# Reordering of the per-step schedule across PE, ACT and DVE, with a peeled last step and a second home for the layer-1 weight parts

A Trainium2 kernel in raw Bass, reviewed for correctness before it was run.

## The reference

~~~python
import numpy as np
import jax
import jax.numpy as jnp
def _softmax(x, axis=-1):
    return jax.nn.softmax(x, axis=axis)
def _gelu(x):
    return jax.nn.gelu(x, approximate=True)
def _silu(x):
    return jax.nn.silu(x)
def _sigmoid(x):
    return jax.nn.sigmoid(x)
def _layernorm(x, axis=-1, eps=1e-05):
    m = jnp.mean(x, axis=axis, keepdims=True)
    v = jnp.var(x, axis=axis, keepdims=True)
    return (x - m) / jnp.sqrt(v + eps)
def _scatter_add(tgt, idx, src, axis=0):
    return tgt.at[idx].add(src)
def _segment_sum(src, seg, n):
    return jax.ops.segment_sum(src, seg, n)
kernel_name = 'mk_gnn_preln_d2_gnn_r8_53c5c5'
def setup_inputs(seed: int=0):
    np.random.seed(seed)
    _w = jnp.asarray
    def _rec_inputs():
        import jax
        import jax.numpy as jnp
        _gk = jax.random.key(seed)
        x = -0.000202 + 1 * jax.random.normal(jax.random.fold_in(_gk, 1), (12500, 64), jnp.float32)
        _s = jax.random.randint(jax.random.fold_in(_gk, 2), (200000,), 0, 12500, jnp.int32)
        _d = jax.random.randint(jax.random.fold_in(_gk, 3), (200000,), 0, 12500, jnp.int32)
        _loop = jnp.arange(12500, dtype=jnp.int32)
        src = jnp.concatenate([_s, _d, _loop])
        dst = jnp.concatenate([_d, _s, _loop])
        _o = jnp.argsort(dst, stable=True)
        src = src[_o]
        dst = dst[_o]
        edge_type_65 = jax.random.randint(jax.random.fold_in(_gk, 13), (412500,), 0, 65, jnp.int32)
        return (x, src, dst, edge_type_65)
    x, src, dst, edge_type_65 = _rec_inputs()
    def _L0_gnn_setup():
        import jax, jax.numpy as jnp
        import numpy as np
        N_SRC = 12500
        N_DST = 12500
        N_EDGES = 200000
        D = 64
        key = jax.random.key(seed)
        k1, k2, k3 = jax.random.split(key, 3)
        src_emb = jax.random.normal(k1, (N_SRC, D), dtype=jnp.float32)
        edge_src = jax.random.randint(k2, (N_EDGES,), 0, N_SRC, dtype=jnp.int64)
        edge_dst = jax.random.randint(k3, (N_EDGES,), 0, N_DST, dtype=jnp.int64)
        return {'src_emb': src_emb, 'edge_src': edge_src, 'edge_dst': edge_dst, 'n_dst': N_DST}
    _L0_gnn_all = _L0_gnn_setup()
    _L0_gnn_in = {k: v for k, v in _L0_gnn_all.items() if k in ()}
    del _L0_gnn_all
    def _L1_gnn_setup():
        import jax, jax.numpy as jnp
        import numpy as np
        N, E, D, R, L = (6250, 75000, 64, 65, 2)
        def _rgcn_conv(x, src, dst, edge_type, W_r, W_root, b):
            n, d = x.shape
            r = W_r.shape[0]
            seg = dst * r + edge_type
            msg = x[src]
            agg = jax.ops.segment_sum(msg, seg, num_segments=n * r).reshape(n, r, d)
            cnt = jax.ops.segment_sum(jnp.ones((msg.shape[0],), x.dtype), seg, num_segments=n * r).reshape(n, r, 1)
            mean = agg / jnp.maximum(cnt, 1.0)
            out = jnp.einsum('nrd,rdk->nk', mean, W_r)
            return out + x @ W_root + b
        key = jax.random.key(seed)
        ks = jax.random.split(key, 10)
        x = jax.random.normal(ks[0], (N, D), dtype=jnp.float32)
        edge_index = jax.random.randint(ks[1], (2, E), 0, N, dtype=jnp.int64)
        edge_type = jax.random.randint(ks[2], (E,), 0, R, dtype=jnp.int64)
        s = 1.0 / np.sqrt(D)
        W = jax.random.normal(ks[3], (L, R, D, D), dtype=jnp.float32) * s
        root = jax.random.normal(ks[4], (L, D, D), dtype=jnp.float32) * s
        bias = jax.random.normal(ks[5], (L, D), dtype=jnp.float32) * 0.01
        res_W = jax.random.normal(ks[6], (L, D, D), dtype=jnp.float32) * s
        res_b = jax.random.normal(ks[7], (L, D), dtype=jnp.float32) * 0.01
        return {'x': x, 'edge_index': edge_index, 'edge_type': edge_type, 'W': W, 'root': root, 'bias': bias, 'res_W': res_W, 'res_b': res_b}
    _L1_gnn_all = _L1_gnn_setup()
    _L1_gnn_in = {k: v for k, v in _L1_gnn_all.items() if k in ('W', 'root', 'bias', 'res_W', 'res_b')}
    del _L1_gnn_all
    return {'x': x, 'src': src, 'dst': dst, 'edge_type_65': edge_type_65, 'L1_gnn_W': _L1_gnn_in['W'], 'L1_gnn_root': _L1_gnn_in['root'], 'L1_gnn_bias': _L1_gnn_in['bias'], 'L1_gnn_res_W': _L1_gnn_in['res_W'], 'L1_gnn_res_b': _L1_gnn_in['res_b']}
def reference(x, src, dst, edge_type_65, L1_gnn_W, L1_gnn_root, L1_gnn_bias, L1_gnn_res_W, L1_gnn_res_b):
    import jax
    import jax.numpy as jnp
    def _L0_gnn_ref(src_emb, edge_src, edge_dst, n_dst):
        import jax, jax.numpy as jnp
        import numpy as np
        N_SRC = 12500
        N_DST = 12500
        N_EDGES = 200000
        D = 64
        n_src = src_emb.shape[0]
        ones = jnp.ones(edge_src.shape[0], dtype=src_emb.dtype)
        out_deg = jax.ops.segment_sum(ones, edge_src, num_segments=n_src)
        in_deg = jax.ops.segment_sum(ones, edge_dst, num_segments=n_dst)
        src_norm = jnp.clip(out_deg, 1.0) ** (-0.5)
        dst_norm = jnp.clip(in_deg, 1.0) ** (-0.5)
        h_src = src_emb * src_norm[:, None]
        msgs = h_src[edge_src]
        agg = jax.ops.segment_sum(msgs, edge_dst, num_segments=n_dst)
        return agg * dst_norm[:, None]
    def _L1_gnn_ref(x, edge_index, edge_type, W, root, bias, res_W, res_b):
        import jax, jax.numpy as jnp
        import numpy as np
        N, E, D, R, L = (6250, 75000, 64, 65, 2)
        def _rgcn_conv(x, src, dst, edge_type, W_r, W_root, b):
            n, d = x.shape
            r = W_r.shape[0]
            seg = dst * r + edge_type
            msg = x[src]
            agg = jax.ops.segment_sum(msg, seg, num_segments=n * r).reshape(n, r, d)
            cnt = jax.ops.segment_sum(jnp.ones((msg.shape[0],), x.dtype), seg, num_segments=n * r).reshape(n, r, 1)
            mean = agg / jnp.maximum(cnt, 1.0)
            out = jnp.einsum('nrd,rdk->nk', mean, W_r)
            return out + x @ W_root + b
        src, dst = (edge_index[0], edge_index[1])
        h = x
        for l in range(W.shape[0]):
            conv = _rgcn_conv(h, src, dst, edge_type, W[l], root[l], bias[l])
            conv = jax.nn.relu(conv)
            res = jax.nn.relu(h @ res_W[l] + res_b[l])
            h = conv + res
        return h
    edge_index = jnp.stack([src, dst])
    h = jnp.maximum(_layernorm(x, axis=-1), 0.0)
    x = x + _L0_gnn_ref(h, src, dst, 12500)
    h = jnp.maximum(_layernorm(x, axis=-1), 0.0)
    x = x + _L1_gnn_ref(h, edge_index, edge_type_65, L1_gnn_W, L1_gnn_root, L1_gnn_bias, L1_gnn_res_W, L1_gnn_res_b)
    return x
_drawn_inputs = setup_inputs
def setup_inputs(seed=0):
    import zlib
    import numpy as np
    out = dict(_drawn_inputs(seed))
    spreads = {}
    factors = {'L1_gnn_bias': 8.0, 'L1_gnn_res_b': 23.448}
    for name, (base, spread) in spreads.items():
        noise = np.random.default_rng([zlib.crc32(name.encode()), seed]).standard_normal(out[name].shape)
        drawn = base * np.exp(spread * noise) if base else spread * noise
        out[name] = jnp.asarray(drawn.astype(out[name].dtype))
    for name, factor in factors.items():
        out[name] = (out[name] * factor).astype(out[name].dtype)
    return out
~~~

## The kernel before

This version passed the check below.

Parts that the change does not touch are left out, as marked.

~~~python
import concourse.bass as bass
from concourse import mybir
from contextlib import ExitStack
P = 128
class Chain:
    def __init__(self, eng, sem):
        self.eng, self.sem, self.n, self.base = eng, sem, 0, 0
    def __call__(self, ins, wait_alone=None):
        self.n += 1
        ins.then_inc(self.sem, 1)
        if wait_alone:
            wait_alone(self.eng, self.sem, self.base + self.n)
        else:
            self.eng.wait_ge(self.sem, self.base + self.n)
    def enter(self, i, per):
        self.before, self.per = self.n, per
        self.base, self.n = i * per + self.before, 0
    def leave(self, rounds):
        assert self.n == self.per, (self.n, self.per)
        self.base, self.n = 0, self.before + rounds * self.per
def column_of(t, T):
    return (2 * t + 1) * P // (2 * T)
def gnn_kernel(nc, N, E, R, D, x, src, dst, etype, W, root, bias, res_W, res_b,
               tile_base, iota_row, part_col, ident_in, step_diff, out):
    f32, bf16, i32 = mybir.dt.float32, mybir.dt.bfloat16, mybir.dt.int32
    ALU, ACT, AX = mybir.AluOpType, mybir.ActivationFunctionType, mybir.AxisListType
    NB = -(-N // P)
    S = NB
    NBK = S + 2
    OFF = P + P // 2
    T = -(-E // (P * S))
    J = 3
    K = T // J
    SIGNS = 4
    ET = S * T
    FULL = E // P
    REST = E - FULL * P
    CH = -(-(ET + T) // P)
    ETP = CH * P
    RUN = P + 1
    RX = R + 2
    YW = RX * D
    BANK = 512
    YC = -(-YW // BANK)
    SG = 3
    YG = -(-YC // SG)
    EPS = 1e-5
    KR = K + 2
    KS = K - 3
    assert T == J * K and S % 2 == 0 and NBK * P * RX < 1 << 24
    ctx = ExitStack()
    with ctx:
        def sb(name, shape, dt):
            return ctx.enter_context(nc.sbuf_tensor(name, shape, dt))
        def pb(name):
            return ctx.enter_context(nc.psum_tensor(name, [P, BANK], f32))
        def sem(name):
            return ctx.enter_context(nc.semaphore(name))
        h0_table = nc.dram_tensor("h0_table", [NBK * P, D], f32, kind="Internal").ap()
        y_table = [nc.dram_tensor(f"y_table{l}", [NBK * P * RX, D], f32, kind="Internal").ap()
                   for l in range(2)]
        key_row = nc.dram_tensor("key_row", [1 + ETP, P], f32, kind="Internal").ap()
        dump = nc.dram_tensor("dump", [P, 2, 16], f32, kind="Internal").ap()
        y_rows = [t.rearrange("(n r) d -> n (r d)", r=RX) for t in y_table]
        x_sb = sb("x_sb", [P, NBK, D], f32)
        src_i = sb("src_i", [P, ETP], i32)
        pair_i = sb("pair_i", [P, ETP], i32)
        dst_rel = sb("dst_rel", [P, ETP], f32)
        key_col = sb("key_col", [P, ETP], f32)
        w_sb = sb("w_sb", [P, ETP], f32)
        scr = sb("scr", [P, max(2 * ETP, NBK * (D + 1), J * KR * P + KS * 3 * P // 2)], f32)
        rows = sb("rows", [P, J, K, D + 1], f32)
        onehot = sb("onehot", [P, 2, K, P], f32)
        w_raw = sb("w_raw", [P, YW], f32)
        ystage = sb("ystage", [P, 2, SG * BANK], f32)
        w_parts = sb("w_parts", [P, 3, YW], bf16)
        agg_t = sb("agg_t", [P, 2, 2 * P], f32)
        brow = sb("brow", [1, 3 * D], f32)
        ones = sb("ones", [1, P], f32)
        idx_st = sb("idx_st", [P, J, K], i32)
        same_more = sb("same_more", [P, 3, 3 * P], bf16)
        iota = sb("iota", [P, 2 * P], bf16)
        iota_f = sb("iota_f", [P, 2 * P], f32)
# ... lines 84 to 97 left out
        flag = sb("flag", [1, 1], i32)
        edge_cnt = sb("edge_cnt", [P, K], f32)
        agg = sb("agg", [P, D], f32)
        stats = sb("stats", [P, 6], f32)
        mv = sb("mv", [P, 2], f32)
        col = sb("col", [P, 4], f32)
        tick = sb("tick", [P, 6], f32)
        nrm = sb("nrm", [P, 4, NBK], f32)
        def flat(t):
            return t[:, :, :].rearrange("p a b -> p (a b)") if len(t.shape) == 3 \
                else t[:, :, :, :].rearrange("p a b c -> p (a b c)")
        w_scr = flat(w_parts).bitcast(f32)
        raw = {"src": w_scr[:, 0:ETP].bitcast(i32), "type": w_sb[:, :].bitcast(i32),
               "dst": scr[:, 0:ETP].bitcast(i32),
               "next": pair_i[:, :], "run": key_col[:, :].bitcast(i32)}
        f_src, f_pair, f_dst = w_scr[:, 0:ETP], w_sb[:, :], scr[:, 0:ETP]
        f_rel, f_key = scr[:, ETP:2 * ETP], w_raw[:, 0:ETP]
        f_next, f_run = pair_i[:, :].bitcast(f32), key_col[:, :]
        in_win = flat(rows)[:, 0:ETP // 2].bitcast(bf16)
        ordered = flat(onehot)[:, 0:ETP // 2].bitcast(bf16)
        src_lo = key_col[:, 0:ET].bitcast(bf16).rearrange("p (t b) -> p t b", b=2)
        src_hi = pair_i[:, 0:ET].bitcast(bf16).rearrange("p (t b) -> p t b", b=2)
        src_bits = dst_rel[:, :].bitcast(i32)
        lo_half = w_scr[:, ETP:ETP + ET // K * SIGNS]
        signs_sb = flat(rows)[:, ETP // 2:ETP // 2 + NBK]
# ... lines 123 to 125 left out
        HB = (NBK + 1) // 2
# ... lines 127 to 137 left out
        TILES = FULL + (1 if REST else 0)
        BEYOND = 1 << 23
        FAR = 1 << 22
        sums_table = [None] + [nc.dram_tensor(f"sums_table{l}", [NBK * P, D + 1], f32, kind="Internal").ap()
                               for l in range(3)]
        pair_table = nc.dram_tensor("pair_table", [NB * P * R, 1], f32, kind="Internal").ap()
        sums_ps = [pb(f"sums_ps{i}") for i in range(2)]
        y_ps = [pb(f"y_ps{i}") for i in range(2)]
        t_ps = ctx.enter_context(nc.psum_tensor("t_ps", [P, 2 * BANK], bf16))
# ... lines 147 to 198 left out
        block_read = [sem(f"block_read{l}") for l in range(3)]
        h_ready = [sem(f"h_ready{l}") for l in range(3)]
        hT_done = [sem(f"hT_done{l}") for l in range(2)]
        hT_ready = [sem(f"hT_ready{l}") for l in range(2)]
        y_done = [sem(f"y_done{l}") for l in range(2)]
        y_read = [sem(f"y_read{l}") for l in range(2)]
        y_saved = [[sem(f"y_saved{l}{k}") for k in range(2)] for l in range(2)]
        rr_loaded = [[sem(f"rr_loaded{l}{k}") for k in range(2)] for l in range(3)]
        key_loaded = [sem(f"key_loaded{j}") for j in range(J)]
        key_used = sem("key_used")
        block = ctx.enter_context(nc.Block())
        N_CONST = 5
        LACK = [max(0, min(K, (S - 1) * T + (j + 1) * K - TILES)) for j in range(J)]
        HEAD = P - OFF % P
        XF = (N - HEAD) // P
        XR = N - HEAD - XF * P
        EVAC = 4
        TG = -(-CH // EVAC)
        assert 0 < XR and XF + 3 == NBK
        def y_cols(c):
            return min(BANK, YW - c * BANK)
        def group_cols(g):
            return min(SG * BANK, YW - g * SG * BANK)
        Y_AFTER = ((), (0, 1), range(2, YG))
        def wait_alone(eng, sem, value):
            eng.wait_ge(sem, value)
            eng.sem_inc(passed, 1)
        @block.sync
        def _(sp):
            def load_weights(l):
                wv = w_raw[:, :].rearrange("d (r k) -> d r k", k=D)
                for half in (0, D):
                    sp.dma_start(wv[half:half + D, 0:R, :], W[l].rearrange("r d k -> d r k"))\
                      .then_inc(w_loaded[l], 16)
                    sp.dma_start(wv[half:half + D, R, :], root[l]).then_inc(w_loaded[l], 16)
                    sp.dma_start(wv[half:half + D, R + 1, :], res_W[l]).then_inc(w_loaded[l], 16)
            def load_biases(l):
                sp.dma_start(brow[:, D:2 * D], bias[l:l + 1, :]).then_inc(w_loaded[l], 16)
                sp.dma_start(brow[:, 2 * D:3 * D], res_b[l:l + 1, :]).then_inc(w_loaded[l], 16)
            for to, of in ((iota_f, iota_row), (pcol, part_col), (tbase, tile_base), (ident, ident_in),
                           (diff, step_diff)):
                sp.dma_start(to if to is diff else to[:, :], of).then_inc(loaded["consts"], 16)
            sp.wait_ge(fill, 7)
            for name, of, ahead in (("src", src, 0), ("dst", dst, 0), ("type", etype, 0), ("next", dst, 1),
# ... lines 243 to 260 left out
            sp.dma_start(key_row[1:1 + ETP, :].rearrange("(c p) e -> p c e", p=P),
                         f_key.rearrange("p (c e) -> p c e", e=P)).then_inc(key_saved, 16)
            sp.dma_start(key_row[0:1, :], f_key[P - 1:P, ETP - P:ETP]).then_inc(key_saved, 16)
            sp.wait_ge(h0_ready, 1)
            sp.dma_start(h0_table.rearrange("(b p) d -> p b d", p=P), xc).then_inc(h0_saved, 16)
# ... lines 266 to 272 left out
            def load_rr(l, s, par):
                sp.dma_start(rr[:, par, :], y_rows[l - 1][bass.ds(s * P, P), R * D:YW])\
                  .then_inc(rr_loaded[l][par], 16)
            def save_y(l, s, u, parts=range(YG)):
                for g in parts:
                    slot = (YG * u + g) % 2
# ... lines 279 to 287 left out
            with sp.If(in_windows == 1):
                for l in range(3):
# ... lines 290 to 292 left out
                    if l >= 1:
                        all_y_saved(l - 1)
                        if l == 1:
                            load_biases(1)
                        sp.dma_start(rr[:, 0, :], y_rows[l - 1][0:P, R * D:YW]).then_inc(rr_loaded[l][0], 16)
                    if l == 0:
                        sp.wait_ge(h0_saved, 16)
                        sp.wait_ge(key_saved, 32)
                        for j in range(J):
                            load_keys(j, j)
                        sp.wait_ge(w_ready[0], 1)
                        load_weights(1)
                    with sp.Fori(0, S // 2) as i:
# ... lines 306 to 328 left out
            with sp.Else():
# ... lines 330 to 337 left out
                for kind in range(4):
# ... lines 339 to 357 left out
                    if l >= 1:
                        sp.dma_start(rr[:, 0, :], y_rows[l - 1][0:P, R * D:YW]).then_inc(rr_loaded[l][0], 16)
                    sp.wait_ge(tile_through[kind], TILES + 1)
                    def load_block(s):
                        wait_alone(sp, block_read[l], s + 1)
# ... lines 363 to 394 left out
        def _(pool):
# ... lines 396 to 409 left out
            G = nc.gpsimd
# ... lines 411 to 416 left out
            G.tensor_tensor(in_win, in_win, ordered, ALU.mult).then_inc(win_ready, 1)
            def fold(of, to, scratch):
                w = D // 2
                while w:
# ... lines 421 to 438 left out
            pool.sem_inc(sq_in, 1)
            G.tensor_scalar(xc, xc, 0.0, None, ALU.max).then_inc(rows_centred, 1)
            pool.wait_ge(win_summed, 1)
            pool.memset(flat(rows), 1.0).then_inc(rows_centred, 1)
# ... lines 443 to 445 left out
            with pool.If(in_windows == 1):
                for l in range(3):
# ... lines 448 to 454 left out
                    def gather_group(s, j, tiles):
                        q = s * J + j
                        wait_alone(pool, idx_staged[l], q + 1)
                        wait_alone(pool, agg_done[l], q + 1)
                        for k in range(tiles):
                            pool.indirect_dma_start(
# ... lines 461 to 468 left out
            with pool.Else():
                for kind in range(4):
                    sums, top = (pair_table, NB * P * R - 1) if kind == 0 else (sums_table[kind], NBK * P - 1)
                    def gather(to, table, idx, top=None):
                        more = {} if top is None else {"bounds_check": top, "oob_is_err": False}
                        pool.indirect_dma_start(out=to, out_offset=None, in_=table,
# ... lines 475 to 492 left out
                    if kind:
                        pool.wait_ge(tile_through[kind - 1], TILES + 1)
                    if kind == 1:
                        pool.wait_ge(h0_saved, 16)
                    if kind >= 2:
                        for slot in range(2):
                            pool.wait_ge(y_saved[kind - 2][slot], 16 * ((YG * NBK + 1 - slot) // 2 + 1))
                    with pool.Fori(0, FULL) as t:
                        add_tile(t)
# ... lines 502 to 504 left out
        def _(act):
            def root_of(n, dst_ap, src_ap, **more):
                act.wait_ge(sq_in, n)
                nc.scalar.activation(dst_ap, src_ap, ACT.Sqrt, **more).then_inc(sq_out, 1)
            def turn(a, to):
                for g in range(TG):
                    n = a * TG + g
                    c0, c1 = g * EVAC * P, min(g * EVAC + EVAC, CH) * P
                    act.wait_ge(tr_done, n + 1)
                    nc.scalar.activation(to[:, c0:c1], y_ps[n % 2][:, 0:c1 - c0], ACT.Copy)\
                      .then_inc(tr_read, 1)
            act.wait_ge(fill, 15)
            act.wait_ge(halves_ready, 1)
            turn(1, dst_rel)
            nc.scalar.activation(col[:, 3:4], lo_half[:, 0:1], ACT.Sign)
            with act.Fori(0, ET // K // 2) as i:
                for v in range(2):
                    q = i * 2 + v
                    act.wait_ge(hist_done, q + 1)
                    for a in range(SIGNS):
                        ins = nc.scalar.activation(hist_oh[:, v, K - SIGNS + a, 0:P], iota[:, 0:P], ACT.Sign,
                                                   bias=lo_half[:, bass.ds(q * SIGNS + a, 1)], scale=-1.0)
                    ins.then_inc(signs_ready, 1)
            act.wait_ge(hist_done, ET // K + 4)
            turn(2, key_col)
            turn(3, pair_i)
            root_of(1, nrm[:, 0, :], nrm[:, 0, :], bias=eps[:, :])
            root_of(2, nrm[:, 1, :], nrm[:, 1, :])
            def stage(l, s, j):
                q0 = s * T + j * K
                idx = pair_i if l else src_i
                of = idx[:, j * K:(j + 1) * K] if isinstance(s, int) else idx[:, bass.ds(q0, K)]
                nc.scalar.activation(idx_st[:, j, :], of, ACT.Copy).then_inc(idx_staged[l], 1)
            def read_sums(l, s, par):
                act.wait_ge(agg_done[l], s * J + J)
                act.wait_ge(block_done[l], s + 1)
                nc.scalar.activation(agg_t[0:D + 1, par, :], sums_ps[par][0:D + 1, 0:2 * P], ACT.Copy)\
                  .then_inc(sums_read[l], 1)
            def copy_hT(l, s):
                act.wait_ge(hT_done[l], s + 1 + 1)
                nc.scalar.activation(hT[:, :, :].rearrange("p a n -> p (a n)"), t_ps[:, 0:2 * P], ACT.Copy)\
                  .then_inc(hT_ready[l], 1)
            def emit_y(l, s, u, i, parts=range(YG), copied=False):
                for g in parts:
                    if g == 0 and not copied:
                        copy_hT(l, s)
                    n = YG * u + g
                    act.wait_ge(y_saved[l][n % 2], (i * YG + n // 2 + 1) * 16)
                    for c in range(g * SG, min(g * SG + SG, YC)):
                        act.wait_ge(y_done[l], s * YC + c + 1)
                        o = (c - g * SG) * BANK
                        nc.scalar.activation(ystage[:, n % 2, o:o + y_cols(c)],
                                             y_ps[c % 2][:, 0:y_cols(c)], ACT.Copy).then_inc(y_read[l], 1)
            act.wait_ge(flag_ready, 1)
            in_windows = act.value_load(flag[0:1, 0:1], min_val=0, max_val=1)
            with act.If(in_windows == 1):
                for l in range(3):
                    act.wait_ge(agg_done[l], J)
                    for j in range(J):
                        stage(l, 0, j)
                    nc.scalar.activation(tick[:, l:l + 1], eps[:, :], ACT.Copy).then_inc(sums_read[l], 1)
                    if l < 2:
                        nc.scalar.activation(col[:, 3:4], eps[:, :], ACT.Copy).then_inc(y_read[l], 1)
                    with act.Fori(0, S // 2) as i:
                        for u in range(2):
                            s = i * 2 + u
                            read_sums(l, s, 1 - u)
                            act.wait_ge(agg_done[l], s * J + 1 + J)
                            stage(l, s + 1, 0)
                            if l == 0:
                                root_of(s * 2 + 3, col[:, 1:2], col[:, 0:1])
                                root_of(s * 2 + 4, col[:, 2:3], mv[:, 1:2], bias=eps[:, :])
                            for j in range(1, J):
                                act.wait_ge(agg_done[l], s * J + j + 1 + J)
                                stage(l, s + 1, j)
                                if l < 2:
                                    emit_y(l, s, u, i, Y_AFTER[j])
                    read_sums(l, S, 1)
                    for s in (S, S + 1):
                        if l == 0:
                            root_of(s * 2 + 3, col[:, 1:2], col[:, 0:1])
                            root_of(s * 2 + 4, col[:, 2:3], mv[:, 1:2], bias=eps[:, :])
                        if l < 2 and s == S:
                            copy_hT(l, s)
                    if l < 2:
                        for s in (S, S + 1):
                            emit_y(l, s, s % 2, S // 2, copied=s == S)
            with act.Else():
                for l in range(2):
                    nc.scalar.activation(col[:, 3:4], eps[:, :], ACT.Copy).then_inc(y_read[l], 1)
                    def finish_act(s, u, i):
                        if l == 0:
# ... lines 597 to 605 left out
        def _(pe):
# ... lines 607 to 609 left out
            def turn(a, name, of):
                pe.wait_ge(f_ready[name], 1)
                for g in range(TG):
# ... lines 613 to 618 left out
                    for c in range(g * EVAC, min(g * EVAC + EVAC, CH)):
                        ins = nc.tensor.transpose(y_ps[n % 2][:, (c % EVAC) * P:(c % EVAC + 1) * P],
                                                  of[:, c * P:(c + 1) * P], ident[:, :])
                    ins.then_inc(tr_done, 1)
            turn(0, "src", f_src)
            turn(1, "rel", f_rel)
# ... lines 625 to 627 left out
            with pe.Fori(0, ET // K // 2) as i:
                for v in range(2):
                    pe.wait_ge(hist_ready, i * 2 + v + 1)
                    for k in range(K):
# ... lines 632 to 634 left out
                        ins = nc.tensor.matmul(ps[:, 0:NBK], hist_oh[:, v, k, 0:P],
                                               hist_oh[:, v, k, P:P + NBK], start=False, stop=False)
                    ins.then_inc(hist_done, 1)
            nc.tensor.matmul(signs_ps[:, 0:NBK], zeros[:, 0:P], zeros[:, 0:NBK], start=False, stop=True)\
              .then_inc(hist_done, 1)
            pe.wait_ge(signs_read, 1)
            nc.tensor.matmul(deg_ps[:, 0:NBK], diff, signs_sb, start=False, stop=True).then_inc(hist_done, 1)
            turn(2, "key", f_key)
            turn(3, "pair", f_pair)
            pe.wait_ge(win_ready, 1)
            for c in range(CH):
                ins = nc.tensor.matmul(block_ps[0:1, 0:P], ones_col[:, :], in_win[:, c * P:(c + 1) * P],
                                       start=c == 0, stop=c == CH - 1)
            ins.then_inc(win_summed, 1)
            def transform(l, s, parts=range(YG)):
                if 0 in parts:
                    pe.wait_ge(h_ready[l], s + 1 + 1)
                    for a in range(2):
                        ins = nc.tensor.transpose(t_ps[:, a * P:(a + 1) * P],
                                                  h_parts[:, a, :, :].rearrange("p b d -> p (b d)"), ident_b[:, :])
                    ins.then_inc(hT_done[l], 1)
                    pe.wait_ge(hT_ready[l], s + 1)
                for c in [c for g in parts for c in range(g * SG, min(g * SG + SG, YC))]:
                    pe.wait_ge(y_read[l], s * YC + max(c - 1, 0) + 1)
                    n = y_cols(c)
                    lastc = c == YC - 1
                    for a in range(3):
                        ins = nc.tensor.matmul(y_ps[c % 2][:, 0:n], hT[:, a // 2, :],
                                               w_parts[:, a, c * BANK:c * BANK + n],
                                               start=a == 0, stop=a == 2 and not lastc)
                    if lastc:
                        o = R * D - c * BANK
                        ins = nc.tensor.matmul(y_ps[c % 2][:, o:o + 2 * D], ones[:, :], brow[:, D:3 * D],
                                               start=False, stop=True)
                    ins.then_inc(y_done[l], 1)
            def clear_sums(par, width, start=True, stop=False):
                return nc.tensor.matmul(sums_ps[par][0:width, 0:2 * P], zeros_b[:, 0:width], zeros_b[:, 0:2 * P],
                                        start=start, stop=stop)
            def turn_block(l, s, par, first=True):
                width = D + 1 if l == 0 else D
                pe.wait_ge(sums_read[l], s + 2 if first else s + 1)
                pe.wait_ge(block_read[l], s + 1)
                halves = ([(1 - par, 0)] if first else []) + [(par, P)]
                for n, (b, o) in enumerate(halves):
                    ins = nc.tensor.matmul(block_ps[:, 0:width], agg_t[0:width, b, o:o + P], ident[0:width, 0:width],
                                           start=n == 0, stop=n == len(halves) - 1)
                ins.then_inc(block_done[l], 1)
            pe.wait_ge(flag_ready, 1)
            in_windows = pe.value_load(flag[0:1, 0:1], min_val=0, max_val=1)
            with pe.If(in_windows == 1):
                for l in range(3):
                    width = D + 1 if l == 0 else D
                    clear_sums(1, D + 1, stop=True).then_inc(agg_done[l], J)
                    nc.tensor.transpose(t_ps[:, 0:P], ident_b[:, :], ident_b[:, :]).then_inc(block_done[l], 1)
                    if l < 2:
                        nc.tensor.transpose(t_ps[:, 0:P], ident_b[:, :], ident_b[:, :]).then_inc(hT_done[l], 1)
                        pe.wait_ge(w_ready[l], 1)
                    def sum_step(i, u, last=False):
                        s = i * 2 + u
                        for j in range(J):
                            q = s * J + j
                            tiles = K - LACK[j] if last else K
                            if j == 0:
                                pe.wait_ge(sums_read[l], s + 1)
                                clear_sums(u, D + 1)
                            if l < 2 and j:
                                transform(l, s, Y_AFTER[j - 1][1:])
                            pe.wait_ge(onehot_ready[l], q + 1)
                            pe.wait_ge(gathered[l][j], s * (16 * K) + 16 * tiles)
                            for k in range(tiles):
                                c = column_of(j * K + k, T)
                                ins = nc.tensor.matmul(sums_ps[u][0:width, c:c + P], rows[:, j, k, 0:width],
                                                       onehot[:, (J * u + j) % 2, k, :], start=False, stop=False)
                            if j == J - 1:
                                ins = clear_sums(u, D + 1, start=False, stop=True)
                            ins.then_inc(agg_done[l], 1)
                            if j == 0:
                                turn_block(l, s, u)
                            if l < 2:
                                transform(l, s, Y_AFTER[j][0:1])
                    with pe.Fori(0, S // 2 - 1) as i:
                        for u in range(2):
                            sum_step(i, u)
                    for u in range(2):
                        sum_step(S // 2 - 1, u, u == 1)
                    turn_block(l, S, 0)
                    turn_block(l, S + 1, 1, False)
                    if l < 2:
                        transform(l, S)
                        transform(l, S + 1)
            with pe.Else():
                for kind in range(4):
# ... lines 727 to 740 left out
                    if l in (0, 1):
                        pe.wait_ge(w_ready[l], 1)
                        nc.tensor.transpose(t_ps[:, 0:P], ident_b[:, :], ident_b[:, :]).then_inc(hT_done[l], 1)
                        with pe.Fori(0, S // 2) as i:
# ... lines 745 to 749 left out
        def _(dve):
            V = nc.vector
# ... lines 752 to 782 left out
            step(V.tensor_scalar_min(src_i[:, :], src_i[:, :], float(NBK * P - 1)))
            V.tensor_copy(col[:, 0:1], eps[:, :]).then_inc(halves_ready, 1)
            dve.wait_ge(loaded["type"], 48)
            step(V.tensor_copy(f_pair, raw["type"]))
# ... lines 787 to 793 left out
            with dve.Fori(0, ET // K // 2) as i:
                for v in range(2):
                    q = i * 2 + v
                    dve.wait_ge(hist_done, q + 1)
                    for of, c0, c1, k in ((src_lo, 0, P, K - SIGNS), (src_hi, P, P + NBK, K)):
                        n = (c1 - c0) // 2
                        ins = V.tensor_tensor(
                            hist_oh[:, v, 0:k, c0:c1].rearrange("p k (n b) -> p k n b", b=2),
                            iota[:, 0:2 * n].rearrange("p (n b) -> p n b", b=2).unsqueeze(1).to_broadcast([P, k, n, 2]),
                            of[:, bass.ds(q * K, k), :].unsqueeze(2).to_broadcast([P, k, n, 2]), ALU.is_equal)
                    ins.then_inc(hist_ready, 1)
            dve.wait_ge(hist_done, ET // K + 3)
            V.tensor_copy(signs_sb, signs_ps[:, 0:NBK]).then_inc(signs_read, 1)
# ... lines 807 to 818 left out
            def make_onehot(l, q, u, j):
                dve.wait_ge(agg_done[l], q + 2)
                for k in range(K):
                    at = bass.ds(q * K + k, 1)
# ... lines 823 to 825 left out
                    else:
                        ins = V.tensor_scalar(to, iota[:, 0:P], dst_rel[:, at], w_sb[:, at], ALU.is_equal, ALU.mult)
                ins.then_inc(onehot_ready[l], 1)
            def weigh(q, j, s):
                dve.wait_ge(key_loaded[j], s * 16 + 16)
                for k in range(K):
                    at = same[:, k, :] if k < KS else same_more[:, k - KS, :]
                    ins = V.tensor_scalar(at, key_b[:, j, k * P:(k + 3) * P],
                                          key_col[:, bass.ds(q * K + k, 1)], None, ALU.is_equal, ALU.add,
                                          accum_out=edge_cnt[:, k:k + 1])
                ins.then_inc(key_used, 1)
                dve.wait_ge(key_used, q + 1)
                step(V.reciprocal(w_sb[:, bass.ds(q * K, K)], edge_cnt[:, :]))
            def split_h(l, s):
                dve.wait_ge(hT_done[l], s + 1)
                step(V.tensor_scalar_max(h_parts[:, :, 0, :],
                                         h[:, :].unsqueeze(1).to_broadcast([P, 2, D]), 0.0))
                step(V.scalar_tensor_tensor(h_rest[:, :], h[:, :], 0.0, h_parts[:, 0, 0, :],
                                            ALU.max, ALU.subtract))
                step(V.tensor_copy(h_parts[:, 0, 1, :], h_rest[:, :]))
                V.tensor_tensor(h_parts[:, 1, 1, :], h_rest[:, :], h_parts[:, 0, 1, :], ALU.subtract)\
                 .then_inc(h_ready[l], 1)
            def split_w(l):
                dve.wait_ge(w_loaded[l], 16 * 8)
                step(V.tensor_copy(w_parts[:, 0, :], w_raw[:, :]))
                step(V.tensor_tensor(w_raw[:, :], w_raw[:, :], w_parts[:, 0, :], ALU.subtract))
                step(V.tensor_copy(w_parts[:, 1, :], w_raw[:, :]))
                step(V.tensor_tensor(w_parts[0:D, 2, :], w_raw[0:D, :], w_parts[0:D, 1, :], ALU.subtract))
                V.tensor_copy(w_parts[D:P, 2, :], w_parts[D:P, 0, :]).then_inc(w_ready[l], 1)
                dve.wait_ge(w_ready[l], 1)
            def finish_block0(s, stored=False):
                at = s if isinstance(s, int) else None
                xs = x_sb[:, at, :] if at is not None else x_sb[:, bass.ds(s, 1), :].rearrange("p a d -> p (a d)")
                if stored:
                    ps = g_block
                    dve.wait_ge(block_loaded[0], (s + 1) * 16)
                else:
                    ps = block_ps
                    dve.wait_ge(block_done[0], s + 2)
                V.tensor_scalar_max(col[:, 0:1], ps[:, D:D + 1], 1.0).then_inc(sq_in, 1)
                dve.wait_ge(sq_out, s * 2 + 3)
                step(V.reciprocal(col[:, 1:2], col[:, 1:2]))
# ... lines 868 to 870 left out
                step(V.bn_stats(stats[:, :], xs), wait_alone)
                V.bn_aggr(mv[:, :], stats[:, :]).then_inc(sq_in, 1)
                dve.wait_ge(sq_out, s * 2 + 4)
                step(V.reciprocal(col[:, 2:3], col[:, 2:3]))
                step(V.tensor_scalar(h[:, :], xs, mv[:, 0:1], col[:, 2:3], ALU.subtract, ALU.mult))
                split_h(0, s)
            def finish_block(l, s, stored=False):
                at = s if isinstance(s, int) else None
                par = s % 2 if at is not None else s_par[0]
# ... lines 880 to 882 left out
                else:
                    ps = block_ps
                    dve.wait_ge(block_done[l], s + 2)
                dve.wait_ge(rr_loaded[l][par], ((s - par) // 2 if at is not None else s_half[0]) * 16 + 16)
                step(V.tensor_scalar_max(rr[:, par, D:2 * D], rr[:, par, D:2 * D], 0.0))
                V.tensor_tensor(agg[:, :], ps[:, 0:D], rr[:, par, 0:D], ALU.add).then_inc(block_read[l], 1)
                dve.wait_ge(block_read[l], s + 2)
                step(V.scalar_tensor_tensor(h[:, :], agg[:, :], 0.0, rr[:, par, D:2 * D], ALU.max, ALU.add))
                if l == 1:
                    split_h(1, s)
                else:
                    xs = x_sb[:, at, :] if at is not None else \
                        x_sb[:, bass.ds(s, 1), :].rearrange("p a d -> p (a d)")
                    V.tensor_tensor(xs, xs, h[:, :], ALU.add).then_inc(h_ready[l], 1)
            s_par, s_half = [0], [None]
            n_before = step.n
            dve.wait_ge(flag_ready, 1)
            in_windows = dve.value_load(flag[0:1, 0:1], min_val=0, max_val=1)
            with dve.If(in_windows == 1):
                for l in range(3):
                    if l < 2:
                        split_w(l)
                    V.tensor_copy(col[:, 0:1], eps[:, :]).then_inc(h_ready[l], 1)
                    V.tensor_copy(tick[:, 3 + l:4 + l], eps[:, :]).then_inc(block_read[l], 1)
                    with dve.Fori(0, S // 2) as i:
                        s_half[0] = i
                        step.enter(i, {0: 2 * (7 + J), 1: 2 * 5, 2: 2 * 2}[l])
                        for u in range(2):
                            s = i * 2 + u
                            s_par[0] = u
                            for j in range(J):
                                q = s * J + j
                                make_onehot(l, q, u, j)
                                if l == 0:
                                    weigh(q, j, s)
                                if j == 1:
                                    finish_block0(s) if l == 0 else finish_block(l, s)
                        step.leave(S // 2)
                    s_half[0] = None
                    for s in (S, S + 1):
                        finish_block0(s) if l == 0 else finish_block(l, s)
            with dve.Else():
                step.n, step.base = n_before, 0
                dve.wait_ge(h0_saved, 16)
                V.memset(scr[:, :], 0.0).then_inc(zeros_ready, 1)
                dve.wait_ge(zeros_ready, 1)
                g_chain = Chain(dve, g_step)
                g_chain(V.memset(g_old, 0.0))
                g_chain(V.memset(g_cnt, 1.0))
                g_chain(V.memset(g_rows[:, D:D + 1], 1.0))
                g_chain(V.tensor_scalar(g_below, iota_f[:, 0:P], pcol[:, 0:1], None, ALU.is_lt))
                for kind in range(4):
                    l = kind - 1
                    if l in (0, 1):
                        split_w(l)
                    def add_tile(t):
# ... lines 939 to 959 left out
                        if kind >= 2:
                            g_chain(V.tensor_scalar_max(g_rank, g_cnt, 1.0))
                            g_chain(V.reciprocal(g_rank, g_rank))
                            g_chain(V.tensor_scalar(g_rows[:, 0:D], g_rows[:, 0:D], g_rank, None, ALU.mult))
                        V.tensor_copy(g_rank, eps[:, :]).then_inc(g_rows_ready[kind], 1)
                        dve.wait_ge(g_summed[kind], t + 1)
                        cols = D + 1 if kind else 1
# ... lines 967 to 992 left out
_NAMES = ["x", "src", "dst", "edge_type_65", "L1_gnn_W", "L1_gnn_root", "L1_gnn_bias", "L1_gnn_res_W",
          "L1_gnn_res_b"]
def layout(N, E):
# ... lines 996 to 1001 left out
    return {
        "tile_base": np.ascontiguousarray(base.reshape(ch, P).T.astype(np.float32)),
        "iota_row": np.tile(np.arange(2 * P, dtype=np.float32), (P, 1)),
# ... lines 1005 to 1008 left out
def kernel(**inputs):
# ... lines 1010 to 1015 left out
    N, D = inputs["x"].shape
    E = inputs["src"].shape[0]
    for name, a in [(n, inputs[n]) for n in _NAMES] + list(layout(N, E).items()):
        a = _np.ascontiguousarray(a)
        arrays[f"in_{name}"] = a
        args.append(nc.dram_tensor(f"in_{name}", a.shape, _mybir.dt.from_np(a.dtype), kind="ExternalInput").ap())
    args.append(nc.dram_tensor("out_0", (N, D), _mybir.dt.float32, kind="ExternalOutput").ap())
# ... lines 1023 to 1026 left out
~~~

## The change

The change shortens the critical path of each aggregation step. The previous block is turned before the first tile group, finished on DVE right after the first one-hot group, and its Y transform and evacuation move one group earlier through `Y_AFTER`. The last step stops at the last tile group that holds real edges (`LAST`), so ACT is peeled in the same way as PE and reads the final sums early. The layer-1 split weights go into `scr`, which is free once layer 0 has used its keys, so they no longer overwrite `w_parts`.

~~~diff
--- before.py
+++ after.py
@@ -67,9 +67,10 @@
         pair_i = sb("pair_i", [P, ETP], i32)
         dst_rel = sb("dst_rel", [P, ETP], f32)
         key_col = sb("key_col", [P, ETP], f32)
         w_sb = sb("w_sb", [P, ETP], f32)
-        scr = sb("scr", [P, max(2 * ETP, NBK * (D + 1), J * KR * P + KS * 3 * P // 2)], f32)
+        scr = sb("scr", [P, max(2 * ETP, NBK * (D + 1), J * KR * P + KS * 3 * P // 2,
+                                 3 * YW // 2)], f32)
         rows = sb("rows", [P, J, K, D + 1], f32)
         onehot = sb("onehot", [P, 2, K, P], f32)
         w_raw = sb("w_raw", [P, YW], f32)
         ystage = sb("ystage", [P, 2, SG * BANK], f32)
@@ -106,8 +107,10 @@
         def flat(t):
             return t[:, :, :].rearrange("p a b -> p (a b)") if len(t.shape) == 3 \
                 else t[:, :, :, :].rearrange("p a b c -> p (a b c)")
         w_scr = flat(w_parts).bitcast(f32)
+        parts_of = [w_parts[:, :, :],
+                    scr[:, 0:3 * YW // 2].bitcast(bf16).rearrange("p (a n) -> p a n", a=3)]
         raw = {"src": w_scr[:, 0:ETP].bitcast(i32), "type": w_sb[:, :].bitcast(i32),
                "dst": scr[:, 0:ETP].bitcast(i32),
                "next": pair_i[:, :], "run": key_col[:, :].bitcast(i32)}
         f_src, f_pair, f_dst = w_scr[:, 0:ETP], w_sb[:, :], scr[:, 0:ETP]
@@ -207,8 +210,9 @@
         key_loaded = [sem(f"key_loaded{j}") for j in range(J)]
         key_used = sem("key_used")
         block = ctx.enter_context(nc.Block())
         N_CONST = 5
+        LAST = (TILES - 1 - (S - 1) * T) // K
         LACK = [max(0, min(K, (S - 1) * T + (j + 1) * K - TILES)) for j in range(J)]
         HEAD = P - OFF % P
         XF = (N - HEAD) // P
         XR = N - HEAD - XF * P
@@ -218,9 +222,9 @@
         def y_cols(c):
             return min(BANK, YW - c * BANK)
         def group_cols(g):
             return min(SG * BANK, YW - g * SG * BANK)
-        Y_AFTER = ((), (0, 1), range(2, YG))
+        Y_AFTER = ((0, 1), range(2, YG), ())
         def wait_alone(eng, sem, value):
             eng.wait_ge(sem, value)
             eng.sem_inc(passed, 1)
         @block.sync
@@ -564,23 +568,31 @@
                         stage(l, 0, j)
                     nc.scalar.activation(tick[:, l:l + 1], eps[:, :], ACT.Copy).then_inc(sums_read[l], 1)
                     if l < 2:
                         nc.scalar.activation(col[:, 3:4], eps[:, :], ACT.Copy).then_inc(y_read[l], 1)
-                    with act.Fori(0, S // 2) as i:
-                        for u in range(2):
-                            s = i * 2 + u
-                            read_sums(l, s, 1 - u)
-                            act.wait_ge(agg_done[l], s * J + 1 + J)
-                            stage(l, s + 1, 0)
-                            if l == 0:
-                                root_of(s * 2 + 3, col[:, 1:2], col[:, 0:1])
-                                root_of(s * 2 + 4, col[:, 2:3], mv[:, 1:2], bias=eps[:, :])
-                            for j in range(1, J):
+                    def act_step(i, u, last=False):
+                        s = i * 2 + u
+                        read_sums(l, s, 1 - u)
+                        act.wait_ge(agg_done[l], s * J + 1 + J)
+                        stage(l, s + 1, 0)
+                        if l == 0:
+                            root_of(s * 2 + 3, col[:, 1:2], col[:, 0:1])
+                            root_of(s * 2 + 4, col[:, 2:3], mv[:, 1:2], bias=eps[:, :])
+                        if l < 2:
+                            emit_y(l, s, u, i, Y_AFTER[0])
+                        if last:
+                            read_sums(l, S, 1)
+                        for j in range(1, J):
+                            if not last:
                                 act.wait_ge(agg_done[l], s * J + j + 1 + J)
                                 stage(l, s + 1, j)
-                                if l < 2:
-                                    emit_y(l, s, u, i, Y_AFTER[j])
-                    read_sums(l, S, 1)
+                            if l < 2:
+                                emit_y(l, s, u, i, Y_AFTER[j])
+                    with act.Fori(0, S // 2 - 1) as i:
+                        for u in range(2):
+                            act_step(i, u)
+                    for u in range(2):
+                        act_step(S // 2 - 1, u, u == 1)
                     for s in (S, S + 1):
                         if l == 0:
                             root_of(s * 2 + 3, col[:, 1:2], col[:, 0:1])
                             root_of(s * 2 + 4, col[:, 2:3], mv[:, 1:2], bias=eps[:, :])
@@ -659,9 +671,9 @@
                     n = y_cols(c)
                     lastc = c == YC - 1
                     for a in range(3):
                         ins = nc.tensor.matmul(y_ps[c % 2][:, 0:n], hT[:, a // 2, :],
-                                               w_parts[:, a, c * BANK:c * BANK + n],
+                                               parts_of[l][:, a, c * BANK:c * BANK + n],
                                                start=a == 0, stop=a == 2 and not lastc)
                     if lastc:
                         o = R * D - c * BANK
                         ins = nc.tensor.matmul(y_ps[c % 2][:, o:o + 2 * D], ones[:, :], brow[:, D:3 * D],
@@ -690,27 +702,27 @@
                         nc.tensor.transpose(t_ps[:, 0:P], ident_b[:, :], ident_b[:, :]).then_inc(hT_done[l], 1)
                         pe.wait_ge(w_ready[l], 1)
                     def sum_step(i, u, last=False):
                         s = i * 2 + u
-                        for j in range(J):
+                        ends = LAST if last else J - 1
+                        for j in range(ends + 1):
                             q = s * J + j
                             tiles = K - LACK[j] if last else K
                             if j == 0:
                                 pe.wait_ge(sums_read[l], s + 1)
                                 clear_sums(u, D + 1)
-                            if l < 2 and j:
+                                turn_block(l, s, u)
+                            elif l < 2:
                                 transform(l, s, Y_AFTER[j - 1][1:])
                             pe.wait_ge(onehot_ready[l], q + 1)
                             pe.wait_ge(gathered[l][j], s * (16 * K) + 16 * tiles)
                             for k in range(tiles):
                                 c = column_of(j * K + k, T)
                                 ins = nc.tensor.matmul(sums_ps[u][0:width, c:c + P], rows[:, j, k, 0:width],
                                                        onehot[:, (J * u + j) % 2, k, :], start=False, stop=False)
-                            if j == J - 1:
+                            if j == ends:
                                 ins = clear_sums(u, D + 1, start=False, stop=True)
-                            ins.then_inc(agg_done[l], 1)
-                            if j == 0:
-                                turn_block(l, s, u)
+                            ins.then_inc(agg_done[l], J - j if j == ends else 1)
                             if l < 2:
                                 transform(l, s, Y_AFTER[j][0:1])
                     with pe.Fori(0, S // 2 - 1) as i:
                         for u in range(2):
@@ -846,13 +858,14 @@
                 V.tensor_tensor(h_parts[:, 1, 1, :], h_rest[:, :], h_parts[:, 0, 1, :], ALU.subtract)\
                  .then_inc(h_ready[l], 1)
             def split_w(l):
                 dve.wait_ge(w_loaded[l], 16 * 8)
-                step(V.tensor_copy(w_parts[:, 0, :], w_raw[:, :]))
-                step(V.tensor_tensor(w_raw[:, :], w_raw[:, :], w_parts[:, 0, :], ALU.subtract))
-                step(V.tensor_copy(w_parts[:, 1, :], w_raw[:, :]))
-                step(V.tensor_tensor(w_parts[0:D, 2, :], w_raw[0:D, :], w_parts[0:D, 1, :], ALU.subtract))
-                V.tensor_copy(w_parts[D:P, 2, :], w_parts[D:P, 0, :]).then_inc(w_ready[l], 1)
+                to = parts_of[l]
+                step(V.tensor_copy(to[:, 0, :], w_raw[:, :]))
+                step(V.tensor_tensor(w_raw[:, :], w_raw[:, :], to[:, 0, :], ALU.subtract))
+                step(V.tensor_copy(to[:, 1, :], w_raw[:, :]))
+                step(V.tensor_tensor(to[0:D, 2, :], w_raw[0:D, :], to[0:D, 1, :], ALU.subtract))
+                V.tensor_copy(to[D:P, 2, :], to[D:P, 0, :]).then_inc(w_ready[l], 1)
                 dve.wait_ge(w_ready[l], 1)
             def finish_block0(s, stored=False):
                 at = s if isinstance(s, int) else None
                 xs = x_sb[:, at, :] if at is not None else x_sb[:, bass.ds(s, 1), :].rearrange("p a d -> p (a d)")
@@ -898,11 +911,10 @@
             n_before = step.n
             dve.wait_ge(flag_ready, 1)
             in_windows = dve.value_load(flag[0:1, 0:1], min_val=0, max_val=1)
             with dve.If(in_windows == 1):
+                split_w(0)
                 for l in range(3):
-                    if l < 2:
-                        split_w(l)
                     V.tensor_copy(col[:, 0:1], eps[:, :]).then_inc(h_ready[l], 1)
                     V.tensor_copy(tick[:, 3 + l:4 + l], eps[:, :]).then_inc(block_read[l], 1)
                     with dve.Fori(0, S // 2) as i:
                         s_half[0] = i
@@ -912,16 +924,18 @@
                             s_par[0] = u
                             for j in range(J):
                                 q = s * J + j
                                 make_onehot(l, q, u, j)
+                                if j == 0:
+                                    finish_block0(s) if l == 0 else finish_block(l, s)
                                 if l == 0:
                                     weigh(q, j, s)
-                                if j == 1:
-                                    finish_block0(s) if l == 0 else finish_block(l, s)
                         step.leave(S // 2)
                     s_half[0] = None
                     for s in (S, S + 1):
                         finish_block0(s) if l == 0 else finish_block(l, s)
+                    if l == 0:
+                        split_w(1)
             with dve.Else():
                 step.n, step.base = n_before, 0
                 dve.wait_ge(h0_saved, 16)
                 V.memset(scr[:, :], 0.0).then_inc(zeros_ready, 1)
~~~

## The check

The check is the build for the chip, then a run in the instruction-level simulator with its race detector on. The run must end, and the outputs must be finite and agree with the reference within bounds. The ways it can end:

A. it passes
B. a data race: two accesses to the same memory (SBUF, PSUM or DRAM) that nothing orders, a PSUM bank conflict among them
C. a semaphore race: a wait that different increments can meet, or an increment or clear that is not ordered with a wait and can change what the wait sees
D. deadlock or hang: instructions wait on each other for ever, whether the build finds the cycle, the simulator stops, or the run times out
E. NaN or inf turns up in an output or on the way
F. wrong values: finite, but they differ from the reference by more than the check allows
G. a read of memory that was never written or still holds another tile's data, or an access out of bounds
H. the build refuses the kernel: no space, an operand or instruction that the hardware rules do not allow, or a check of the builder such as low-precision accumulation
I. the chip stops the program with an error

## The review, before the run

Numbers used: S=98, T=33, J=3, K=11, TILES=3223, YC=9, YG=3, ETP=3328. This gives LAST = (3222-3201)//11 = 1 and LACK = [0,0,11].

**Least trusted: index staging in the peeled ACT steps.** `stage` is unchanged and chooses its source by type: `of = idx[:, j * K:(j + 1) * K] if isinstance(s, int) else idx[:, bass.ds(q0, K)]`. The integer arm ignores `q0`. It is right only for `stage(l, 0, j)`, until now the only call with a Python integer.

The new `act_step(S // 2 - 1, u, u == 1)` passes i=48, so `s` is the integer 96 and then 97.
- At s=96, ACT calls `stage(l, 97, j)` for j=0,1,2. Each call copies columns 0..10, 11..21 or 22..32. The right columns start at 97*33 + j*11 = 3201, 3212 and 3223.
- At s=97, `stage(l, 98, 0)` is wrong too, but no gather uses it.

Pool then gathers step 97 (groups 0 and 1, 22 tiles) with step 0's sources, from `src_i` in layer 0 and `pair_i` in layers 1 and 2. The one-hots and weights still belong to step 97. The last 412500-409728 = 2772 edges therefore add the wrong rows, which is about the last 84 destination nodes. All semaphore counts are right and all indices are valid and finite. Nothing stops the run. The error reaches the output directly and, through the Y tables, also spreads to neighbours in later layers.

**Second doubt: `scr` as `parts_of[1]`.** `split_w(1)` writes f32 columns 0..6431 of `scr`, which during layer 0 appears to hold `key_b` and `same`. The `scr` size stays 6656. DVE's own reads come before the write in program order, with waits between. SP prefetches keys, and its loop body is not shown. If it loads step S on the last trip, nothing shown waits for that DMA: DVE's highest wait is `s * 16 + 16` at s=97. The later `w_loaded` wait may not cover it: the Trainium skill's "DMA: Bandwidth & Descriptors" says completion is not FIFO per issuing engine. That would be a data race caught before the values are compared.

**Checked and safe:**
- `agg_done`: it starts at 3. In the last step j=0 brings it to 295 and j=1 adds `J - j` = 2, giving 297. `read_sums(l, S, 1)` waits for 297, and DVE's last one-hot waits for 295.
- `idx_staged`: 3 + 97*3 + 1 = 295, and a gather of q=293 needs 294.
- `sums_read`: 1 + 98 + 1 = 100, and `turn_block(l, S, 0)` needs 100.
- `block_done`: it is 99 before `read_sums(l, S, 1)`, which needs 99.
- Early `turn_block(l, s, u)`: it needs `read_sums` of step s, whose own waits are for step s-1 groups and `block_done >= s+1`. There is no cycle.
- `agg_t` reuse is held by the `block_done` wait, and `block_ps` reuse by `block_read >= s+1`.
- DVE finishing at j=0: the one-hot for j=0 is issued first, so PE can finish group 0. ACT then supplies the roots, and PE's `h_ready >= s+2` is met.
- Y groups: PE runs group 0 after the j=0 tiles, group 1 before the j=1 tiles and group 2 after them. ACT emits (0,1) before it waits for j=1. All three fit within j<=1, so the short last step loses none.
- The unread last one-hot (slot 1) is followed by DVE waits before that slot is written again.
- PSUM groups: `clear_sums` still opens and closes each bank's group, and `turn_block` uses another bank.
- `step` counts per round are unchanged. `split_w(1)` keeps its place in DVE order.
- The Else path should not run for these inputs.

**Chances:** A 0.02, B 0.26, C 0.02, D 0.04, E 0.01, F 0.62, G 0.01, H 0.01, I 0.01.

Forecast: F

## The result

The version gave wrong values.

~~~text
output 0 (12500, 64): relative error 1.061e-01 (under 2e-2 is asked for); farthest at (12494, 27): 54.72413635253906 for 1.0178487300872803
~~~

## The repair

A later version passed the same check. Against the failing version:

~~~diff
--- before.py
+++ after.py
@@ -206,18 +206,19 @@
         y_done = [sem(f"y_done{l}") for l in range(2)]
         y_read = [sem(f"y_read{l}") for l in range(2)]
         y_saved = [[sem(f"y_saved{l}{k}") for k in range(2)] for l in range(2)]
         rr_loaded = [[sem(f"rr_loaded{l}{k}") for k in range(2)] for l in range(3)]
         key_loaded = [sem(f"key_loaded{j}") for j in range(J)]
         key_used = sem("key_used")
         block = ctx.enter_context(nc.Block())
         N_CONST = 5
         LAST = (TILES - 1 - (S - 1) * T) // K
+        assert LAST >= 1 and YG == 3
         LACK = [max(0, min(K, (S - 1) * T + (j + 1) * K - TILES)) for j in range(J)]
         HEAD = P - OFF % P
         XF = (N - HEAD) // P
         XR = N - HEAD - XF * P
         EVAC = 4
         TG = -(-CH // EVAC)
         assert 0 < XR and XF + 3 == NBK
         def y_cols(c):
             return min(BANK, YW - c * BANK)
@@ -531,19 +532,19 @@
                     ins.then_inc(signs_ready, 1)
             act.wait_ge(hist_done, ET // K + 4)
             turn(2, key_col)
             turn(3, pair_i)
             root_of(1, nrm[:, 0, :], nrm[:, 0, :], bias=eps[:, :])
             root_of(2, nrm[:, 1, :], nrm[:, 1, :])
             def stage(l, s, j):
                 q0 = s * T + j * K
                 idx = pair_i if l else src_i
-                of = idx[:, j * K:(j + 1) * K] if isinstance(s, int) else idx[:, bass.ds(q0, K)]
+                of = idx[:, q0:q0 + K] if isinstance(s, int) else idx[:, bass.ds(q0, K)]
                 nc.scalar.activation(idx_st[:, j, :], of, ACT.Copy).then_inc(idx_staged[l], 1)
             def read_sums(l, s, par):
                 act.wait_ge(agg_done[l], s * J + J)
                 act.wait_ge(block_done[l], s + 1)
                 nc.scalar.activation(agg_t[0:D + 1, par, :], sums_ps[par][0:D + 1, 0:2 * P], ACT.Copy)\
                   .then_inc(sums_read[l], 1)
             def copy_hT(l, s):
                 act.wait_ge(hT_done[l], s + 1 + 1)
                 nc.scalar.activation(hT[:, :, :].rearrange("p a n -> p (a n)"), t_ps[:, 0:2 * P], ACT.Copy)\
@@ -573,22 +574,22 @@
                         s = i * 2 + u
                         read_sums(l, s, 1 - u)
                         act.wait_ge(agg_done[l], s * J + 1 + J)
                         stage(l, s + 1, 0)
                         if l == 0:
                             root_of(s * 2 + 3, col[:, 1:2], col[:, 0:1])
                             root_of(s * 2 + 4, col[:, 2:3], mv[:, 1:2], bias=eps[:, :])
                         if l < 2:
                             emit_y(l, s, u, i, Y_AFTER[0])
-                        if last:
-                            read_sums(l, S, 1)
                         for j in range(1, J):
-                            if not last:
+                            if last and j == LAST:
+                                read_sums(l, S, 1)
+                            elif not last:
                                 act.wait_ge(agg_done[l], s * J + j + 1 + J)
                                 stage(l, s + 1, j)
                             if l < 2:
                                 emit_y(l, s, u, i, Y_AFTER[j])
                     with act.Fori(0, S // 2 - 1) as i:
                         for u in range(2):
                             act_step(i, u)
                     for u in range(2):
                         act_step(S // 2 - 1, u, u == 1)
@@ -928,18 +929,20 @@
                                 if j == 0:
                                     finish_block0(s) if l == 0 else finish_block(l, s)
                                 if l == 0:
                                     weigh(q, j, s)
                         step.leave(S // 2)
                     s_half[0] = None
                     for s in (S, S + 1):
                         finish_block0(s) if l == 0 else finish_block(l, s)
                     if l == 0:
+                        for j in range(J):
+                            dve.wait_ge(key_loaded[j], S * 16 + 16)
                         split_w(1)
             with dve.Else():
                 step.n, step.base = n_before, 0
                 dve.wait_ge(h0_saved, 16)
                 V.memset(scr[:, :], 0.0).then_inc(zeros_ready, 1)
                 dve.wait_ge(zeros_ready, 1)
                 g_chain = Chain(dve, g_step)
                 g_chain(V.memset(g_old, 0.0))
                 g_chain(V.memset(g_cnt, 1.0))
~~~

## Which parts matter

Each of these was run through the same check:

- only the part of the repair at lines 215 to 215 (from `LACK = [max(0, min(K, (S - 1) * T + (j + 1) * K - TILES)) for j in ran`) of the failing version: gave wrong values, as before
- only the part of the repair at lines 540 to 540 (from `of = idx[:, j * K:(j + 1) * K] if isinstance(s, int) else idx[:, bass.`) of the failing version: passed the check
- only the part of the repair at lines 582 to 585 (from `if last:`) of the failing version: gave wrong values, as before
- only the part of the repair at lines 937 to 937 (from `split_w(1)`) of the failing version: gave wrong values, as before

## Why

**The fault.** `stage` chooses its source columns by the type of `s`:

`of = idx[:, j * K:(j + 1) * K] if isinstance(s, int) else idx[:, bass.ds(q0, K)]`

The integer arm leaves out `q0 = s * T + j * K`. It is correct only at s = 0, where `q0` equals `j * K`. Before the change the one integer call in the code shown was `stage(l, 0, j)`. Every other call shown used the loop variable of `act.Fori` and took the `bass.ds` arm.

The change peels the last trip: `act_step(S // 2 - 1, u, u == 1)`. There `i` is the Python integer 48, so `s` is 96, then 97. At s = 96 the calls are `stage(l, 97, j)` for j = 0, 1, 2. They should copy columns starting at 3201, 3212 and 3223, but copy columns starting at 0, 11 and 22.

At s = 97 `stage(l, 98, 0)` is wrong too. Pool has no gather for a step 98, so it does no harm.

**How the message comes about.** Step 97 holds tiles 3201 to 3222, which are edges 409728 to 412499, 2772 in all. Their one-hots, and the weights of layers 1 and 2, are still indexed by `q * K + k`, so they belong to step 97. The rows gathered for them belong to step 0. This happens in all three layers, with `src_i` in layer 0 and `pair_i` in the other two.

Edges are sorted by destination at about 33 per node, so about the last 84 nodes, from roughly 12416 on, receive wrong sums. The worst element reported is (12494, 27), inside that range. Wrong rows also reach other nodes as sources in later layers. The staged indices are real indices of other edges, and the semaphore counts do not depend on which columns are copied. The run therefore ends and only the comparison fails.

**The repair.** The line `of = idx[:, q0:q0 + K] if isinstance(s, int) else idx[:, bass.ds(q0, K)]` makes both arms name the same columns. Alone it passed the check, so it is a cure and not a silencer. For the harmless call at step 98 it reads columns 3234 to 3244, inside ETP = 3328.

The other parts each left the wrong values in place when run alone:
- The assert on `LAST` and `YG` holds at this size (1 and 3) and emits nothing.
- Moving `read_sums(l, S, 1)` to `j == LAST` changes nothing here. With LAST = 1 it lands before the first `emit_y` of that loop, where it already stood.
- The waits on `key_loaded[j]` before `split_w(1)` guard the reuse of `scr`, a separate matter.

**What is not settled.** The repaired version waits for `S * 16 + 16` = 1584 and ends, so `key_loaded` does reach a count above DVE's earlier maximum of 1568. A key load beyond the last one used therefore exists. The one-line repair passed without this wait, with the race detector on. Whether something else orders that load before `split_w(1)`, or the detector does not see the pair, cannot be told from the code shown. How the error is spread over the rows is not printed.

## On a chip

The fault would do the same harm on a chip. The source columns of the peeled step are fixed when the program is built, so every run would gather step 0's rows for step 97, and nothing in this fault raises an error. This rests on the code; no chip run is shown.

## The review in hindsight

The forecast was right in letter and in cause. The deciding step was to ask what type `s` has after the peel and then to read the unchanged helper: "The integer arm ignores `q0`." Working out columns 3201, 3212 and 3223 against 0, 11 and 22 turned that into a count of 2772 edges and about 84 nodes, and the reported element lies among them.

The weak spot is the 0.26 given to a race on `scr`. The load suspected there exists, as the repair's wait shows, but the check reported no race, even with the index line repaired alone. The review argued from DVE's highest `key_loaded` wait, from `w_loaded` and from completion order. It did not mention that `split_w(1)` waits for all eight loads of `w_loaded[1]`, and that two of them come from `load_biases(1)`, issued after `all_y_saved(l - 1)`. That puts them late in SP's program. By the skill's rules on completion order a late place in that program is by itself no proof, so the doubt was fair but weighted high.

## What to carry to other kernels

When a trip is peeled out of a hardware loop, the loop variable becomes a Python integer. Read every helper the peeled body calls for `isinstance` branches, and evaluate the integer arm at the peeled value, not only at 0. Semaphore counts that come out right say nothing about which columns were copied. An error farthest in the last rows of a sorted output is a reason to check the addresses of the last step.
